# Two transformer layers with linear and causal attention and routed experts

A Trainium2 kernel in raw Bass, and a series of changes to it. Each change is traced through the code, then its result is given.

Each engine runs its own program of phases: normalisation and routing logits, attention, per-tile expert products, and a gather that adds the expert output back to `X`. Inside a phase, `steps` drives a software pipeline in which step `t` works on tile `t` at one stage and on earlier tiles at later stages, with two slots chosen by parity for buffers such as `xs`, `hs` and `ys`. In the expert phase SP loads rows and stores results, PE transposes and multiplies in PSUM banks, ACT evacuates and applies the activation, and DVE adds the biases. Ordering between engines comes from plain semaphores such as `s_route` and from `Count` semaphores, whose `start` gives a head count so that waits on negative tile indices pass. Pool scatters normalised rows into `sorted_x` and gathers from `sorted_y` with indirect DMAs.

## The inputs

The reference program's inputs, by name, type and shape:

~~~text
L0_attn_x: float32 [16, 512, 128]
L0_attn_Wq: float32 [128, 128]
L0_attn_bq: float32 [128]
L0_attn_Wk: float32 [128, 128]
L0_attn_bk: float32 [128]
L0_attn_Wv: float32 [128, 128]
L0_attn_bv: float32 [128]
L0_attn_Wo: float32 [128, 128]
L0_attn_bo: float32 [128]
L0_attn_R: float32 [8, 8]
L0_ffn_rms_w: float32 [128]
L0_ffn_gate_w: float32 [8, 128]
L0_ffn_W1: float32 [8, 128, 512]
L0_ffn_b1: float32 [8, 512]
L0_ffn_W2: float32 [8, 512, 128]
L0_ffn_b2: float32 [8, 128]
L1_attn_W_DQ: float32 [64, 8]
L1_attn_W_UQ: float32 [8, 64]
L1_attn_W_DKV: float32 [128, 8]
L1_attn_W_UKV: float32 [16, 128]
L1_attn_W_QR: float32 [64, 8]
L1_attn_W_KR: float32 [64, 8]
L1_attn_W_O: float32 [8, 8]
L1_attn_q_norm_w: float32 [8]
L1_attn_k_norm_w: float32 [8]
L1_ffn_centroids: float32 [8, 128]
L1_ffn_w1: float32 [8, 128, 512]
L1_ffn_b1: float32 [8, 512]
L1_ffn_w2: float32 [8, 512, 128]
L1_ffn_b2: float32 [8, 128]
L1_ffn_gamma: float32 [8, 128]
L1_ffn_beta: float32 [8, 128]
~~~

## The kernel

This version passes the check below. Parts that the changes do not touch are left out, as marked.

~~~python
from contextlib import ExitStack
import numpy as np
import concourse.bass as bass
from concourse import mybir
F32 = mybir.dt.float32
BF16 = mybir.dt.bfloat16
I32 = mybir.dt.int32
ALU = mybir.AluOpType
ACT = mybir.ActivationFunctionType
AX_X = mybir.AxisListType.X
P = 128
D = 128
SEQ = 512
BATCHES = 16
TPB = SEQ // P
TILES = BATCHES * TPB
HEADS = 16
HD = D // HEADS
PAIRS = HEADS // 2
QUADS = HEADS // 4
E = 8
F = 512
FC = F // P
SLOT_TILES = TILES + E
HEAD = 2
X_LOADS = 4
LOW = -1e30
PARTS = [(0, 0), (1, 0), (2, 0), (0, 1), (1, 1), (0, 2)]
K_STACK = len(PARTS) * HD
K_FULL = K_STACK + 3
ARENA = 17200
LN_EPS = 1e-5
RMS_EPS0 = 1e-6
RMS_EPS1 = 1.1920929e-07
FFN_EPS1 = 1e-5
def expert_of(eng, reg, table, tile):
    eng.reg_load(reg, table[0:1, bass.ds(tile, 1)])
    return eng.snap(reg, min_val=0, max_val=E - 1)
class Count:
    def __init__(self, handle, per, head=HEAD):
        self.handle, self.per, self.head = handle, per, head
    def at(self, k, c):
        return k * self.per + (self.per * self.head + c)
    def start(self, eng):
        eng.sem_inc(self.handle, self.per * self.head)
def steps(eng, items, depth, body, peel=0):
    begin = max(depth + depth % 2, peel)
    turns = (items - begin) // 2
    flags = lambda t: [0 <= t - s < items for s in range(depth + 1)]
    for t in range(begin):
        body(t, t % 2, t // 2, flags(t))
    if turns == 1:
        for u in range(2):
            body(begin + u, u, begin // 2, flags(begin + u))
    elif turns > 1:
        with eng.Fori(0, turns) as turn:
            for u in range(2):
                body(turn * 2 + (begin + u), u, turn + begin // 2, [True] * (depth + 1))
    for t in range(begin + 2 * turns, items + depth):
        body(t, t % 2, t // 2, flags(t))
def build(nc, x, Wq, bq, Wk, bk, Wv, bv, Wo, bo, R, rms_w, gate_w, W1, b1, W2, b2,
# ... lines 62 to 64 left out
    with ctx:
        def sb(name, shape, dt=F32):
            return ctx.enter_context(nc.sbuf_tensor(name, shape, dt))
        def sem(name):
            return ctx.enter_context(nc.semaphore(name))
        def count(name, per=1, head=HEAD):
            return Count(sem(name), per, head)
        bank = [ctx.enter_context(nc.psum_tensor(f"bank{i}", [P, 512], F32)) for i in range(8)]
        sorted_x = nc.dram_tensor("sorted_x", (SLOT_TILES * P, D), F32, kind="Internal").ap()
        sorted_y = nc.dram_tensor("sorted_y", (SLOT_TILES * P, D), F32, kind="Internal").ap()
        parts_d = [nc.dram_tensor(f"parts_d{u}", (P, 6, SEQ), BF16, kind="Internal").ap() for u in range(2)]
        mrow_d = [nc.dram_tensor(f"mrow_d{h}", (24, SEQ), BF16, kind="Internal").ap() for h in range(2)]
        X = sb("X", [P, TILES, D])
# ... lines 78 to 108 left out
        PROJ = sb("PROJ", [P, 4 * P])
        nrm8 = sb("nrm8", [HD, 2])
        kwbc = sb("kwbc", [P, HD])
        MV = sb("MV", [P, TILES, 2])
        RS = sb("RS", [P, TILES])
        R2 = sb("R2", [P, TILES])
        tmp64 = sb("tmp64", [P, 4, TILES])
        LG = sb("LG", [P, TILES, E])
# ... lines 117 to 122 left out
        EID = sb("EID", [P, SLOT_TILES], I32)
        POS = sb("POS", [P, TILES], I32)
        SC = sb("SC", [P, TILES])
# ... lines 126 to 134 left out
        def carve(n, dt=F32):
            a = at_[0]
            at_[0] += n
            assert at_[0] <= ARENA, at_[0]
            v = arena[:, a:a + n]
            return v if dt == F32 else v.bitcast(dt)
# ... lines 141 to 164 left out
        MX = carve(HEADS * TPB)
# ... lines 166 to 225 left out
        N_W = 16 * 25
        block = ctx.enter_context(nc.Block())
        @block.sync
        def _(sp):
            for c in counts_by_engine["sp"]:
                c.start(sp)
            small = [
# ... lines 233 to 239 left out
                (wsm[0:64, 0, HD:2 * HD], W_QR), (wsm[0:64, 0, 2 * HD:3 * HD], W_KR), (wsm[0:HD, 4, 0:HD], W_O),
                (nrm8[:, 0:1], q_norm_w.unsqueeze(1)), (kwbc[:, :], k_norm_w.partition_broadcast(P)),
                (b1L[0][:, :], b1.rearrange("e (c f) -> (e c) f", c=FC)),
            ]
            assert 16 * len(small) == N_W
            xt = x.rearrange("b (t p) d -> p (b t) d", p=P)
            n_x = TILES // X_LOADS
            def load_x(i):
                sp.dma_start(X[:, i * n_x:(i + 1) * n_x, :], xt[:, i * n_x:(i + 1) * n_x, :]).then_inc(s_x[i], 16)
# ... lines 249 to 254 left out
            zt = sorted_x.rearrange("(n p) d -> n p d", p=P)
            for n in range(SLOT_TILES // TPB):
                sp.dma_start(zt[n * TPB:(n + 1) * TPB].rearrange("t p d -> p t d"),
                             zeros512[:, :].rearrange("p (t d) -> p t d", t=TPB)).then_inc(s_zd, 16)
            for e in range(0, E, 2):
                sp.dma_start(W1s[:, e * F:(e + 2) * F].rearrange("p (e f) -> p e f", e=2),
                             W1[e:e + 2].rearrange("e d f -> d e f")).then_inc(s_wf0, 16)
                sp.dma_start(W2s[:, e * F:(e + 2) * F].rearrange("p (ec d) -> p ec d", ec=2 * FC),
                             W2[e:e + 2].rearrange("e (c p) d -> p (e c) d", p=P)).then_inc(s_wf0, 16)
            sp.dma_start(b2bc[:, :].rearrange("p (e d) -> p e d", e=E), b2.partition_broadcast(P)).then_inc(s_wf0, 16)
            def expert_io(l):
                for u in range(2):
                    sp.wait_ge(s_scat[l][u].handle, s_scat[l][u].at(BATCHES // 2 - 1, 64))
                def step(t, u, half, active):
                    if active[0]:
                        sp.wait_ge(cD[l]["d_T"].handle, cD[l]["d_T"].at(t - 2, 1))
                        sp.dma_start(xin[u], sorted_x[bass.ds(t * P, P), :]).then_inc(s_xin[l][u].handle, 16)
                    if active[4]:
                        w = u
                        sp.wait_ge(cD[l]["d_ys"].handle, cD[l]["d_ys"].at(t - 4, 1))
                        sp.dma_start(sorted_y[bass.ds((t - 4) * P, P), :], ys[w]).then_inc(s_yout[l][w].handle, 16)
                steps(sp, SLOT_TILES, 4, step)
            sp.wait_ge(cC["c_x"].handle, cC["c_x"].at(BATCHES - 1, 1))
            expert_io(0)
            sp.wait_ge(cD[0]["d_y"].handle, cD[0]["d_y"].at(SLOT_TILES - 1, 1))
            sp.wait_ge(cD[0]["d_ys"].handle, cD[0]["d_ys"].at(SLOT_TILES - 1, 1))
            for e in range(0, E, 2):
                sp.dma_start(W1s[:, e * F:(e + 2) * F].rearrange("p (e f) -> p e f", e=2),
                             w1[e:e + 2].rearrange("e d f -> d e f")).then_inc(s_wf1, 16)
                sp.dma_start(W2s[:, e * F:(e + 2) * F].rearrange("p (ec d) -> p ec d", ec=2 * FC),
                             w2[e:e + 2].rearrange("e (c p) d -> p (e c) d", p=P)).then_inc(s_wf1, 16)
            sp.dma_start(b2bc[:, :].rearrange("p (e d) -> p e d", e=E), fb2.partition_broadcast(P)).then_inc(s_wf1, 16)
            sp.dma_start(b1L[1][:, :], fb1.rearrange("e (c f) -> (e c) f", c=FC)).then_inc(s_wf1, 16)
            sp.wait_ge(s_one, 1)
            def attention_io(t, u, half, active):
                b, w = t - 1, (u + 1) % 2
                if active[0]:
# ... lines 292 to 297 left out
                def stack(h):
                    src = parts_d[u].rearrange("(pair par d) s t -> par s d pair t", par=2, d=HD)
                    for par in range(2):
                        for r, (pq, pk) in enumerate(PARTS):
                            rows = slice(64 * par + HD * r, 64 * par + HD * r + HD)
                            sp.dma_start(qst[u][rows, 4 * h:4 * h + 4, :], src[par][pq][:, 4 * h:4 * h + 4, :]) \
                                .then_inc(s_stack[u][h].handle, 16)
                            sp.dma_start(kst[u][rows, 4 * h:4 * h + 4, :], src[par][3 + pk][:, 4 * h:4 * h + 4, :]) \
                                .then_inc(s_stack[u][h].handle, 16)
                def mrows(k, w, h):
                    sp.wait_ge(cF["f_mTc"].handle, cF["f_mTc"].at(k, h + 1))
                    sp.wait_ge(s_mrl[h].handle, s_mrl[h].at(k - 1, 32))
                    sp.dma_start(mrow_d[h], mrowT[h][0:24, :]).then_inc(s_mrw[h].handle, 16)
                    sp.wait_ge(s_mrw[h].handle, s_mrw[h].at(k, 16))
                    src = mrow_d[h].rearrange("(s pair par) t -> par s pair t", pair=4, par=2)
                    for par in range(2):
                        rows = slice(64 * par + K_STACK, 64 * par + K_FULL)
                        sp.dma_start(qst[w][rows, 4 * h:4 * h + 4, :], src[par]).then_inc(s_mrl[h].handle, 16)
# ... lines 316 to 331 left out
            def store(t, u, half, active):
                sp.wait_ge(cG[1].handle, cG[1].at(t, 1))
                sp.dma_start(od[:, tiles_of(t), :], X[:, tiles_of(t), :]).then_inc(s_out, 16)
            steps(sp, BATCHES, 0, store)
            sp.wait_ge(s_out, 16 * BATCHES)
        @block.gpsimd
        def _(pool):
# ... lines 339 to 373 left out
            def scatter(l, k, u, half):
                pool.nop(nofuse=True)
                for t in range(TPB):
                    g.indirect_dma_start(sorted_x[:, :], bass.IndirectOffsetOnAxis(ap=idx[:, u, t:t + 1], axis=0),
                                         xr[:, u, t * D:(t + 1) * D], None).then_inc(s_scat[l][u].handle, 16)
            def scaled_rows(k, u):
                g.tensor_tensor(v3(xr[:, u, :], TPB), v3(xs[:, u, :], TPB),
                                R2[:, tiles_of(k)].unsqueeze(2).to_broadcast([P, TPB, D]), ALU.mult)
                return g.tensor_copy(idx[:, u, :], POS[:, tiles_of(k)])
            pool.wait_ge(s_route, 1)
            pool.wait_ge(s_zd, 16 * (SLOT_TILES // TPB))
            def layer0(t, u, half, active):
                pool.wait_ge(cC["c_xs"].handle, cC["c_xs"].at(t, 1))
                pool.wait_ge(s_scat[0][u].handle, s_scat[0][u].at(half - 1, 64))
                scaled_rows(t, u).then_inc(cC["c_xr"].handle, 1)
                pool.wait_ge(cC["c_xr"].handle, cC["c_xr"].at(t, 1))
                scatter(0, t, u, half)
            steps(pool, BATCHES, 0, layer0, 2)
            def gather(l):
                for u in range(2):
                    pool.wait_ge(s_yout[l][u].handle, s_yout[l][u].at(SLOT_TILES // 2 - 1, 16))
                    pool.wait_ge(s_scat[l][u].handle, s_scat[l][u].at(BATCHES // 2 - 1, 64))
                def step(t, u, half, active):
                    pool.wait_ge(cG[l].handle, cG[l].at(t - 2, 1))
                    pool.wait_ge(s_gat[l][u].handle, s_gat[l][u].at(half - 1, 64))
                    pool.nop(nofuse=True)
                    g.tensor_copy(idx[:, u, :], POS[:, tiles_of(t)]).then_inc(c_idx[l].handle, 1)
                    pool.wait_ge(c_idx[l].handle, c_idx[l].at(t, 1))
                    pool.nop(nofuse=True)
                    for j in range(TPB):
                        g.indirect_dma_start(yg[:, u, j * D:(j + 1) * D], None, sorted_y[:, :],
                                             bass.IndirectOffsetOnAxis(ap=idx[:, u, j:j + 1], axis=0)) \
                            .then_inc(s_gat[l][u].handle, 16)
# ... lines 407 to 416 left out
            def layer1(t, u, half, active):
# ... lines 418 to 424 left out
                if active[0]:
# ... lines 426 to 428 left out
                    g.tensor_tensor(X[:, tiles_of(t), :], X[:, tiles_of(t), :], v3(xs[:, u, :], TPB),
                                    ALU.add).then_inc(cF["f_xadd"].handle, 1)
                    pool.wait_ge(cF["f_xr"].handle, cF["f_xr"].at(t, 1))
                    scatter(1, t, u, half)
                    pool.wait_ge(cF["f_Ae"].handle, cF["f_Ae"].at(t, 5))
                    pool.wait_ge(cF["f_ms"].handle, cF["f_ms"].at(t - 1, 1))
                    qk = raw[:, :, 0:256]
                    g.tensor_tensor(v3(sq, TPB), qk, qk, ALU.mult).then_inc(cF["f_sq"].handle, 1)
                    pool.wait_ge(cF["f_kn0"].handle, cF["f_kn0"].at(t, 1))
                    k3 = kn.rearrange("p (n d) -> p n d", d=HD)
# ... lines 439 to 455 left out
        def _(dve):
# ... lines 457 to 460 left out
            def tt(out, a, b, op):
                return v.tensor_tensor(out, a, b, op)
# ... lines 463 to 494 left out
            def stats_of_batch(k):
                for t in range(TPB):
                    v.bn_stats(st6[:, t, :], X[:, k * TPB + t, :])
                dve.drain()
                for t in range(TPB):
                    v.bn_aggr(mv4[:, t, :], st6[:, t, :])
                dve.drain()
                return v.tensor_copy(MV[:, tiles_of(k), :], mv4[:, :, :])
            n_sqrt = [0]
            def rsqrt64(dst, src):
                dve.drain()
                v.tensor_copy(tmp64[:, 0, :], src).then_inc(s_stat, 1)
                n_sqrt[0] += 1
                dve.wait_ge(s_sq, n_sqrt[0])
                v.reciprocal(dst, tmp64[:, 1, :])
                dve.drain()
                tt(tmp64[:, 2, :], dst, dst, ALU.mult)
                dve.drain()
                tt(tmp64[:, 2, :], tmp64[:, 2, :], src, ALU.mult)
                dve.drain()
                v.tensor_scalar(tmp64[:, 2, :], tmp64[:, 2, :], -0.5, 1.5, ALU.mult, ALU.add)
                dve.drain()
                tt(dst, dst, tmp64[:, 2, :], ALU.mult)
                dve.drain()
            def norms(eps2):
                dve.drain()
                v.tensor_scalar(tmp64[:, 3, :], MV[:, :, 1], LN_EPS, None, ALU.add)
                rsqrt64(RS[:, :], tmp64[:, 3, :])
                tt(tmp64[:, 3, :], RS[:, :], RS[:, :], ALU.mult)
                dve.drain()
                tt(tmp64[:, 3, :], tmp64[:, 3, :], MV[:, :, 1], ALU.mult)
                dve.drain()
                v.tensor_scalar(tmp64[:, 3, :], tmp64[:, 3, :], eps2, None, ALU.add)
                rsqrt64(R2[:, :], tmp64[:, 3, :])
            def normalize(k, u):
                for t in range(TPB):
                    ins = v.tensor_scalar(xs[:, u, t * D:(t + 1) * D], X[:, k * TPB + t, :],
                                          MV[:, k * TPB + t, 0:1], RS[:, bass.ds(k * TPB + t, 1)],
                                          ALU.subtract, ALU.mult)
                return ins
            def logits(l):
                c = cB[l]
                def step(t, u, half, active):
                    if active[0]:
                        dve.wait_ge(c["b_T"].handle, c["b_T"].at(t - 2, 1))
                        normalize(t, u).then_inc(c["b_xs"].handle, 1)
                    if active[1]:
                        w = (u + 1) % 2
                        dve.wait_ge(c["b_lg"].handle, c["b_lg"].at(t - 1, 1))
                        v.tensor_copy(LG[:, tiles_of(t - 1), :],
                                      v3(bank[2 + w][:, 0:TPB * E], TPB)).then_inc(c["b_lgc"].handle, 1)
                steps(dve, BATCHES, 1, step)
            n_pe = [0]
            def route(l):
                dve.drain()
                if l == 0:
                    tt(LG[:, :, :], LG[:, :, :], R2[:, :].unsqueeze(2).to_broadcast([P, TILES, E]), ALU.mult)
                    dve.drain()
                m = tmp64[:, 0, :]
                v.tensor_reduce(m, LG[:, :, :], AX_X, ALU.max)
                dve.drain()
                bc = lambda a: a.unsqueeze(2).to_broadcast([P, TILES, E])
                t3 = lambda i: rt[:, i, :].rearrange("p (t e) -> p t e", e=E)
                tt(t3(0), LG[:, :, :], bc(m), ALU.is_ge)
                dve.drain()
                tt(t3(0), t3(0), iotaE[:, :].unsqueeze(1).to_broadcast([P, TILES, E]), ALU.mult)
                dve.drain()
                v.tensor_reduce(tmp64[:, 1, :], t3(0), AX_X, ALU.max)
                if l == 0:
                    tt(t3(1), LG[:, :, :], bc(m), ALU.subtract)
                    dve.drain()
                    v.tensor_copy(t3(2), t3(1)).then_inc(s_rt_dv, 1)
# ... lines 567 to 632 left out
            def attention0(t, u, half, active):
# ... lines 634 to 639 left out
                if active[1]:
                    dve.wait_ge(c["c_qkv"].handle, c["c_qkv"].at(t - 1, 1))
                    dve.wait_ge(c["c_kv"].handle, c["c_kv"].at(t - 3 + 0, 1))
                    tt(v3(v_s[w], TPB), v3(bank[3][:, :], TPB),
                       bvo[:, 0, :].unsqueeze(1).to_broadcast([P, TPB, D]), ALU.add).then_inc(c["c_v"].handle, 1)
                if active[2]:
                    k = t - 2
                    dve.wait_ge(c["c_exp"].handle, c["c_exp"].at(k, 1))
                    q3 = qp.rearrange("p (n d) -> p n d", d=HD)
                    v.tensor_reduce(qs, q3, AX_X, ALU.add)
                    dve.drain()
                    v.tensor_scalar(qs, qs, 1e-8, None, ALU.add)
                    dve.drain()
                    v.reciprocal(qr, qs)
                    dve.drain()
                    dve.wait_ge(c["c_qzT"].handle, c["c_qzT"].at(k - 1, 1))
                    tt(qz.rearrange("p (n d) -> p n d", d=HD), q3,
                       qr.unsqueeze(2).to_broadcast([P, TPB * HEADS, HD]), ALU.mult).then_inc(c["c_qz"].handle, 1)
                    dve.wait_ge(c["c_kv"].handle, c["c_kv"].at(k, 1))
                    tt(kvm, bank[7][:, 0:P], blk[:, :], ALU.mult).then_inc(c["c_kvm"].handle, 1)
                    dve.wait_ge(c["c_qzT"].handle, c["c_qzT"].at(k, 1))
                    v.tensor_copy(qzT, bank[6][:, :]).then_inc(c["c_qzTc"].handle, 1)
                    dve.wait_ge(c["c_kvo"].handle, c["c_kvo"].at(k, 1))
                    v.tensor_copy(kvo, bank[7][:, P:2 * P]).then_inc(c["c_kvoc"].handle, 1)
                    dve.wait_ge(c["c_o"].handle, c["c_o"].at(k, 1))
                    tt(v3(ot, TPB), v3(bank[0][:, :], TPB),
                       bvo[:, 1, :].unsqueeze(1).to_broadcast([P, TPB, D]), ALU.add)
                    dve.drain()
                    tt(X[:, tiles_of(k), :], X[:, tiles_of(k), :], v3(ot, TPB), ALU.add) \
                        .then_inc(c["c_x"].handle, 1)
            steps(dve, BATCHES, 2, attention0)
            def experts(l):
                c = cD[l]
                def step(t, u, half, active):
                    if active[1]:
                        k, w = t - 1, (u + 1) % 2
                        e = expert_of(dve, dve_e, EID, k)
                        dve.wait_ge(c["d_hT"].handle, c["d_hT"].at(k, 1))
                        dve.wait_ge(c["d_ha"].handle, c["d_ha"].at(k - 2, 1))
                        tt(v3(hb[w], FC), v3(bank[3 + w][:, :], FC),
                           b1T[:, bass.ds(e * FC, FC)].unsqueeze(2).to_broadcast([P, FC, P]), ALU.add) \
                            .then_inc(c["d_hb"].handle, 1)
                    if active[3]:
                        k, w = t - 3, (u + 1) % 2
                        dve.wait_ge(c["d_y"].handle, c["d_y"].at(k, 1))
                        dve.wait_ge(s_yout[l][w].handle, s_yout[l][w].at(half + u - 3, 16))
                        e = expert_of(dve, dve_e, EID, k)
                        tt(ys[w], bank[5 + w][:, 0:D], b2bc[:, bass.ds(e * D, D)], ALU.add) \
                            .then_inc(c["d_ys"].handle, 1)
                steps(dve, SLOT_TILES, 3, step)
            def combine(l, with_stats):
                def step(t, u, half, active):
                    dve.wait_ge(s_gat[l][u].handle, s_gat[l][u].at(half, 64))
                    if l == 1:
                        dve.wait_ge(cF["f_fin"].handle, cF["f_fin"].at(t, 1))
                    for j in range(TPB):
                        ins = v.scalar_tensor_tensor(out=X[:, t * TPB + j, :], in0=yg[:, u, j * D:(j + 1) * D],
                                                     scalar=SC[:, bass.ds(t * TPB + j, 1)], op0=ALU.mult,
                                                     in1=X[:, t * TPB + j, :], op1=ALU.add)
                    ins.then_inc(cG[l].handle, 1)
                    if with_stats:
                        dve.drain()
                        stats_of_batch(t)
                steps(dve, BATCHES, 0, step)
            experts(0)
            combine(0, True)
# ... lines 706 to 709 left out
            dve.wait_ge(s_set_pe, 4)
            v.tensor_copy(rt[:, 0, 0:E * FC], bank[1][:, 0:E * FC])
            dve.drain()
            tt(b1T[:, :], rt[:, 0, 0:E * FC], bank[2][:, 0:E * FC], ALU.add)
            for e in range(E):
                ins = v.tensor_scalar(W1s[:, e * F:(e + 1) * F], W1s[:, e * F:(e + 1) * F],
                                      gbT[:, e:e + 1], None, ALU.mult)
            ins.then_inc(s_f1, 1)
            s_items = [(h, qt) for h in range(HEADS) for qt in range(TPB)]
            def attention1(t, u, half, active):
# ... lines 720 to 722 left out
                def at(name, i, n):
                    dve.wait_ge(c[name].handle, c[name].at(i, n))
                def maximum(n):
                    h, qt = s_items[n]
                    width = (qt + 1) * P
                    at("f_S", b, n + 1)
                    at("f_mx", b, n - 1)
                    dve.nop(nofuse=True)
                    v.tensor_tensor_reduce(out=junk[:, n % 2, 0:width], in0=bank[n % 2][:, 0:width],
                                           in1=maskS[:, SEQ - width:], scale=1.0, scalar=3 * LOW,
                                           op0=ALU.add, op1=ALU.max, accum_out=MX[:, qt * HEADS + h:qt * HEADS + h + 1]) \
                        .then_inc(c["f_mx"].handle, 1)
                def max_parts(h):
# ... lines 736 to 747 left out
                    dve.drain()
                    tt(mp[:, :, 2, :], r[1], mp[:, :, 1, :], ALU.subtract).then_inc(c["f_mp"].handle, 1)
                def prepare(n):
                    if n == 0:
# ... lines 752 to 754 left out
                    if n == 20:
                        at("f_sq", a, 1)
                        v.tensor_reduce(ms, sq.rearrange("p (n d) -> p n d", d=HD), AX_X, ALU.add)
                        dve.drain()
                        v.tensor_scalar(ms, ms, 1.0 / HD, RMS_EPS1, ALU.mult, ALU.add).then_inc(c["f_ms"].handle, 1)
                    if n == 26:
                        at("f_ln", a, 1)
# ... lines 762 to 776 left out
                    if n in (40, 46):
# ... lines 778 to 781 left out
                        if i == 0:
                            v.scalar_tensor_tensor(out=r1[:, 0, :], in0=src, scalar=vecs[:, 3:4], op0=ALU.mult,
                                                   in1=parts[:, 0, :], op1=ALU.subtract).then_inc(c["f_r1"].handle, 1)
                        else:
                            tt(r1[:, 1, :], src, parts[:, 3, :], ALU.subtract).then_inc(c["f_r1"].handle, 1)
                def normalized_output(qd):
                    at("f_OT", k, qd + 1)
                    o4 = bank[7][:, :].rearrange("p (t j r) -> p t j r", t=TPB, r=32)
                    v.reciprocal(rden.rearrange("p (t j) -> p t j", t=TPB), o4[:, :, :, HD])
                    dve.drain()
                    if qd == 0:
                        at("f_fin", k - 1, 1)
                    tt(att.rearrange("p (t g j d) -> p t g j d", t=TPB, g=QUADS, d=HD)[:, :, qd],
                       o4[:, :, :, 0:HD], rden.rearrange("p (t j) -> p t j", t=TPB).unsqueeze(3)
                       .to_broadcast([P, TPB, 4, HD]), ALU.mult).then_inc(c["f_att"].handle, 1)
                for n in range(64):
                    if active[0]:
# ... lines 799 to 813 left out
        def _(act):
# ... lines 815 to 817 left out
            def root(n):
                act.wait_ge(s_stat, n)
                s.activation(tmp64[:, 1, :], tmp64[:, 0, :], ACT.Sqrt).then_inc(s_sq, 1)
            def transposed(l):
                c = cB[l]
                def step(t, u, half, active):
                    act.wait_ge(c["b_T"].handle, c["b_T"].at(t, 1))
                    act.wait_ge(c["b_lg"].handle, c["b_lg"].at(t - 2, 1))
                    s.copy(xT[:, u, :], bank[u][:, :]).then_inc(c["b_xT"].handle, 1)
                steps(act, BATCHES, 0, step)
            root(1)
            root(2)
# ... lines 830 to 832 left out
            def attention0(t, u, half, active):
                c = cC
                if active[0]:
                    act.wait_ge(c["c_T"].handle, c["c_T"].at(t, 1))
                    act.wait_ge(c["c_qkv"].handle, c["c_qkv"].at(t - 1, 1))
                    s.copy(xT[:, 0, :], bank[0][:, :]).then_inc(c["c_xT"].handle, 1)
                    act.wait_ge(c["c_qkv"].handle, c["c_qkv"].at(t, 1))
                    act.wait_ge(c["c_proj"].handle, c["c_proj"].at(t - 1, 1))
                    s.activation(qT, bank[1][:, :], ACT.Identity, bias=vecs[:, 0:1])
                    s.activation(qsq, bank[1][:, :], ACT.Square, bias=vecs[:, 0:1])
                    s.activation(kT, bank[2][:, :], ACT.Identity, bias=vecs[:, 1:2])
                    s.activation(ksq, bank[2][:, :], ACT.Square, bias=vecs[:, 1:2]).then_inc(c["c_qk"].handle, 1)
                if active[1]:
                    k = t - 1
                    act.wait_ge(c["c_proj"].handle, c["c_proj"].at(k, 1))
                    act.wait_ge(c["c_kv"].handle, c["c_kv"].at(k - 1, 1))
                    act.wait_ge(c["c_qz"].handle, c["c_qz"].at(k - 1, 1))
                    s.activation(kp, bank[5][:, :], ACT.Exp)
                    s.activation(qp, bank[4][:, :], ACT.Exp).then_inc(c["c_exp"].handle, 1)
            steps(act, BATCHES, 1, attention0)
            def experts(l, func):
                c = cD[l]
                def step(t, u, half, active):
                    if active[0]:
                        act.wait_ge(c["d_T"].handle, c["d_T"].at(t, 1))
                        act.wait_ge(c["d_h"].handle, c["d_h"].at(t - 2, 1))
                        s.copy(xinT[u], bank[0][:, u * P:u * P + P]).then_inc(c["d_xT"].handle, 1)
                        act.wait_ge(c["d_h"].handle, c["d_h"].at(t, 1))
                        act.wait_ge(c["d_hT"].handle, c["d_hT"].at(t - 2, 1))
                        s.copy(hs[u], bank[1 + u][:, :]).then_inc(c["d_hs"].handle, 1)
                    if active[1]:
                        k, w = t - 1, (u + 1) % 2
                        act.wait_ge(c["d_hb"].handle, c["d_hb"].at(k, 1))
                        act.wait_ge(c["d_y"].handle, c["d_y"].at(k - 2, 1))
                        s.activation(ha[w], hb[w], func).then_inc(c["d_ha"].handle, 1)
                steps(act, SLOT_TILES, 1, step)
            experts(0, ACT.Silu)
            root(3)
            root(4)
            transposed(1)
            act.wait_ge(s_rt_dv, 3)
            s.activation(tmp64[:, 2, :], tmp64[:, 2, :], ACT.Exp, scale=-1.0).then_inc(s_rt_ac, 1)
            act.wait_ge(s_route, 2)
            def attention1(t, u, half, active):
                c = cF
                a, b, k = t, t - 1, t - 2
                w = (u + 1) % 2
                def at(name, i, n):
                    act.wait_ge(c[name].handle, c[name].at(i, n))
                def prepare(n):
                    if n == 1:
                        at("f_A", a, 1)
                        at("f_A", a - 1, 5)
                        s.copy(xT[:, 0, :], bank[6][:, :]).then_inc(c["f_Ae"].handle, 1)
                    if n in (4, 7, 10, 13):
                        j = (n - 4) // 3
                        at("f_A", a, j + 2)
                        if j == 0:
                            at("f_kn", a - 1, 1)
                            at("f_qn", a - 1, 1)
                            at("f_va", a - 1, 1)
                        s.copy(raw[:, j, :], bank[6][:, 0:384])
                        s.copy(vst[:, j, :], bank[6][:, 384:512]).then_inc(c["f_Ae"].handle, 1)
                    if n == 23:
                        at("f_ms", a, 1)
# ... lines 898 to 900 left out
                    if n in (39, 45):
# ... lines 902 to 907 left out
                        else:
                            s.copy(parts[:, 3, :], bank[6][:, :]).then_inc(cF["f_p1"].handle, 1)
                    if n == 50:
                        at("f_r1", a, 2)
                        s.copy(parts[:, 1, :], r1[:, 0, :])
                        s.copy(parts[:, 4, :], r1[:, 1, :]).then_inc(c["f_p2"].handle, 1)
                def max_rows(h):
                    at("f_mT", b, h + 1)
                    act.wait_ge(s_mrw[h].handle, s_mrw[h].at(b - 1, 16))
                    s.copy(mrowT[h][0:24, :], bank[7][:, 0:256].bitcast(BF16)[0:24, :]) \
                        .then_inc(c["f_mTc"].handle, 1)
# ... lines 919 to 935 left out
            def evacuate_output(act, at, k, qd):
                at("f_PV", k, 16 * qd + 16)
                at("f_OT", k, qd)
                s.copy(OTs, bank[4 + qd % 2][:, :]).then_inc(cF["f_O"].handle, 1)
            steps(act, BATCHES, 2, attention1)
            experts(1, ACT.Relu)
        @block.tensor
        def _(pe):
# ... lines 944 to 946 left out
            pe_e = [pe.alloc_register(f"pe_expert{i}") for i in range(2)]
            def product(out, lhsT, rhs, start=True, stop=True, skip=False):
                return mm(out, lhsT, rhs, start=start, stop=stop, skip_group_check=skip)
            def transpose(out, in_, n=P):
                return nc.tensor.transpose(out, in_, ident[0:n, 0:n])
# ... lines 952 to 964 left out
            product(bank[2][:, P:P + HD], wsm[0:HD, 1, :], Rn[:, :])
            product(bank[2][:, 136:137], wsm[0:HD, 1, :], nrm8[:, 0:1]).then_inc(s_set_pe, 1)
            pe.wait_ge(s_set_dv, 3)
            product(bank[3][:, P:2 * P], wrep[:, 2, :], wrep[:, 3, :])
            product(bank[3][:, 2 * P:3 * P], wrep[0:64, 5, :], wrep[0:64, 4, :])
            product(bank[3][:, 3 * P:4 * P], wrep[:, 2, :], wrep[:, 7, :])
            product(bank[3][:, 0:P], wrep[0:64, 0, :], wrep[0:64, 1, :]).then_inc(s_set_pe, 1)
            def logits(l):
                c = cB[l]
                def step(t, u, half, active):
                    if active[0]:
                        pe.wait_ge(c["b_xs"].handle, c["b_xs"].at(t, 1))
                        pe.wait_ge(c["b_xT"].handle, c["b_xT"].at(t - 2, 1))
                        for j in range(TPB):
                            ins = transpose(bank[u][:, j * P:(j + 1) * P], xs[:, u, j * D:(j + 1) * D])
                        ins.then_inc(c["b_T"].handle, 1)
                    if active[1]:
                        k, w = t - 1, (u + 1) % 2
                        pe.wait_ge(c["b_xT"].handle, c["b_xT"].at(k, 1))
                        pe.wait_ge(c["b_lgc"].handle, c["b_lgc"].at(k - 2, 1))
                        for j in range(TPB):
                            ins = product(bank[2 + w][:, j * E:(j + 1) * E], xT[:, w, j * P:(j + 1) * P], glT[:, l, :])
                        ins.then_inc(c["b_lg"].handle, 1)
                steps(pe, BATCHES, 1, step)
            def route(l):
                pe.wait_ge(s_rt_dv, 2 * l + 2)
                oh = ohE[:, :, :].rearrange("p e t -> p (e t)")
                product(bank[0][:, :], onesb[:, :], oh)
                product(bank[1][:, :], tri[:, :], oh).then_inc(s_rt_pe, 1)
            pe.wait_ge(s_set_dv, 4)
            logits(0)
            route(0)
            pe.wait_ge(s_route, 1)
            def attention0(t, u, half, active):
# ... lines 999 to 1013 left out
                if active[1]:
# ... lines 1015 to 1017 left out
                    for bk_, a, b in ((4, qT, qsq), (5, kT, ksq)):
                        for j in range(TPB):
                            cols = slice(j * P, (j + 1) * P)
                            product(bank[bk_][:, cols], a[:, cols], Rblk[:, :], stop=False)
                            ins = product(bank[bk_][:, cols], b[:, cols], sqblk[:, :], start=False)
                    ins.then_inc(c["c_proj"].handle, 1)
                if active[2]:
# ... lines 1025 to 1028 left out
                    for j in range(TPB):
                        cols = slice(j * P, (j + 1) * P)
                        ins = product(bank[7][:, 0:P], v_s[w][:, cols], kp[:, cols], start=(j == 0), stop=(j == TPB - 1))
                    ins.then_inc(c["c_kv"].handle, 1)
                    pe.wait_ge(c["c_qz"].handle, c["c_qz"].at(k, 1))
# ... lines 1034 to 1037 left out
                    pe.wait_ge(c["c_kvm"].handle, c["c_kvm"].at(k, 1))
                    product(bank[7][:, P:2 * P], kvm, wT[:, 3, :]).then_inc(c["c_kvo"].handle, 1)
                    pe.wait_ge(c["c_kvoc"].handle, c["c_kvoc"].at(k, 1))
                    pe.wait_ge(c["c_qzTc"].handle, c["c_qzTc"].at(k, 1))
                    if active[0]:
                        pe.wait_ge(c["c_xT"].handle, c["c_xT"].at(t, 1))
                    for j in range(TPB):
                        ins = product(bank[0][:, j * P:(j + 1) * P], qzT[:, j * P:(j + 1) * P], kvo)
                    ins.then_inc(c["c_o"].handle, 1)
            steps(pe, BATCHES, 2, attention0)
            def experts(l):
                c = cD[l]
                def step(t, u, half, active):
                    w = (u + 1) % 2
                    if active[0]:
                        pe.wait_ge(s_xin[l][u].handle, s_xin[l][u].at(half, 16))
                        pe.wait_ge(c["d_xT"].handle, c["d_xT"].at(t - 2, 1))
                        transpose(bank[0][:, u * P:u * P + P], xin[u]).then_inc(c["d_T"].handle, 1)
                    if active[3]:
                        k = t - 3
                        e = expert_of(pe, pe_e[1], EID, k)
                        pe.wait_ge(c["d_ha"].handle, c["d_ha"].at(k, 1))
                        pe.wait_ge(c["d_ys"].handle, c["d_ys"].at(k - 2, 1))
                        for j in range(FC):
                            ins = product(bank[5 + w][:, 0:D], ha[w][:, j * P:(j + 1) * P],
                                          W2s[:, bass.ds(e * (FC * D) + j * D, D)], start=(j == 0), stop=(j == FC - 1))
                        ins.then_inc(c["d_y"].handle, 1)
                    if active[0]:
                        e = expert_of(pe, pe_e[0], EID, t)
                        pe.wait_ge(c["d_xT"].handle, c["d_xT"].at(t, 1))
                        pe.wait_ge(c["d_hs"].handle, c["d_hs"].at(t - 2, 1))
                        product(bank[1 + u][:, :], xinT[u], W1s[:, bass.ds(e * F, F)]).then_inc(c["d_h"].handle, 1)
                    if active[1]:
                        k = t - 1
                        pe.wait_ge(c["d_hs"].handle, c["d_hs"].at(k, 1))
                        pe.wait_ge(c["d_hb"].handle, c["d_hb"].at(k - 2, 1))
                        for j in range(FC):
                            ins = transpose(bank[3 + w][:, j * P:(j + 1) * P], hs[w][:, j * P:(j + 1) * P])
                        ins.then_inc(c["d_hT"].handle, 1)
                steps(pe, SLOT_TILES, 3, step)
            pe.wait_ge(cC["c_x"].handle, cC["c_x"].at(BATCHES - 1, 1))
            experts(0)
            logits(1)
            route(1)
            pe.wait_ge(s_route, 2)
            pe.wait_ge(s_wf1, 16 * 10)
            transpose(bank[1][:, 0:E * FC], b1L[1][:, :], E * FC)
            for e in range(E):
                for j in range(FC):
                    ins = product(bank[2][:, e * FC + j:e * FC + j + 1], W1s[:, e * F + j * P:e * F + (j + 1) * P],
                                  gbT[:, E + e:E + e + 1])
            ins.then_inc(s_set_pe, 1)
            pe.wait_ge(s_f1, 1)
            s_items = [(h, qt) for h in range(HEADS) for qt in range(TPB)]
            def attention1(t, u, half, active):
# ... lines 1093 to 1095 left out
                def at(name, i, n):
                    pe.wait_ge(c[name].handle, c[name].at(i, n))
                def prepare(n):
                    if n == 0:
                        at("f_xs", a, 1)
                        at("f_r1", a - 1, 2)
                        for j in range(TPB):
                            ins = transpose(bank[6][:, j * P:(j + 1) * P], xs[:, u, j * D:(j + 1) * D])
                        ins.then_inc(c["f_A"].handle, 1)
                    if n in (3, 6, 9, 12):
                        j = n // 3 - 1
                        at("f_Ae", a, j + 1)
                        product(bank[6][:, :], xT[:, 0, j * P:(j + 1) * P], PROJ[:, :]).then_inc(c["f_A"].handle, 1)
                    if n in (38, 44):
                        if n == 38:
# ... lines 1111 to 1120 left out
                def score(n):
                    h, qt = s_items[n]
                    r = slice(64 * (h % 2), 64 * (h % 2) + K_STACK)
                    if n in (0, 32):
                        pe.wait_ge(s_stack[w][n // 32].handle, s_stack[w][n // 32].at(half + u - 1, 384))
                    at("f_mx", b, n - 1)
                    product(bank[n % 2][:, 0:(qt + 1) * P], qst[w][r, h // 2, qt * P:(qt + 1) * P],
                            kst[w][r, h // 2, 0:(qt + 1) * P]).then_inc(c["f_S"].handle, 1)
                def score_T(n):
                    pair, kt, par = n // 8, (n % 8) // 2, n % 2
                    r = slice(64 * par, 64 * par + K_FULL)
                    if n in (0, 32):
                        pe.wait_ge(s_mrl[n // 32].handle, s_mrl[n // 32].at(k, 32))
                    at("f_P", k, n - 1)
                    wide = SEQ - kt * P
                    product(bank[2 + par][:, 0:wide], kst[u][r, pair, kt * P:(kt + 1) * P],
                            qst[u][r, pair, kt * P:SEQ], stop=False)
                    product(bank[2 + par][:, 0:P], identb[:, :], maskT[:, :], start=False).then_inc(c["f_ST"].handle, 1)
                def values(n):
                    pair, kt, par = n // 8, (n % 8) // 2, n % 2
# ... lines 1141 to 1153 left out
                def output_T(qd):
                    at("f_O", k, qd + 1)
                    at("f_att", k, qd)
                    if qd == 0:
                        at("f_mTc", k, 2)
                    elif active[1]:
                        at("f_mTc", b, 1)
                    for j in range(TPB):
                        ins = transpose(bank[7][:, j * P:(j + 1) * P], OTs[:, j * P:(j + 1) * P])
                    ins.then_inc(c["f_OT"].handle, 1)
                def max_rows(h):
                    at("f_mp", b, h + 1)
                    at("f_mTc", b - 1 + h, 2 - h)
                    if active[2]:
                        at("f_att", k, 1 if h == 0 else 4)
                    mp = mparts[:, 96 * h:96 * h + 96].rearrange("p (q s) -> p q s", q=TPB)
                    pb = bank[7][:, 0:256].bitcast(BF16)
                    for q in range(TPB):
                        ins = nc.tensor.transpose(pb[0:24, q * P:(q + 1) * P], mp[:, q, :], identb[:, :])
                    ins.then_inc(c["f_mT"].handle, 1)
# ... lines 1174 to 1195 left out
_INS = ['L0_attn_x', 'L0_attn_Wq', 'L0_attn_bq', 'L0_attn_Wk', 'L0_attn_bk', 'L0_attn_Wv', 'L0_attn_bv', 'L0_attn_Wo',
# ... lines 1197 to 1200 left out
def kernel(**inputs):
# ... lines 1202 to 1206 left out
    for name in _INS:
        a = np.ascontiguousarray(inputs[name])
        arrays[f"in_{name}"] = a
        args.append(nc.dram_tensor(f"in_{name}", a.shape, mybir.dt.from_np(a.dtype), kind="ExternalInput").ap())
    args.append(nc.dram_tensor("out_x", (BATCHES, SEQ, D), F32, kind="ExternalOutput").ap())
# ... lines 1212 to 1215 left out
~~~

## The check

Each version is built for the chip and then run in the instruction-level simulator with its race detector on. The run must end, and the outputs must be finite and agree with the reference within bounds. A version can fail by a data race (a PSUM bank conflict among them), a semaphore race, a deadlock, NaN or inf, wrong values, a read of memory that it has not written, or a refusal by the build. The simulator fills memory that was never written with NaN and refuses most reads of bytes that still belong to an earlier tile.

## Change 1, to the kernel above

~~~diff
--- before.py
+++ after.py
@@ -269,11 +269,11 @@
                     if active[0]:
                         sp.wait_ge(cD[l]["d_T"].handle, cD[l]["d_T"].at(t - 2, 1))
                         sp.dma_start(xin[u], sorted_x[bass.ds(t * P, P), :]).then_inc(s_xin[l][u].handle, 16)
-                    if active[4]:
-                        w = u
-                        sp.wait_ge(cD[l]["d_ys"].handle, cD[l]["d_ys"].at(t - 4, 1))
-                        sp.dma_start(sorted_y[bass.ds((t - 4) * P, P), :], ys[w]).then_inc(s_yout[l][w].handle, 16)
-                steps(sp, SLOT_TILES, 4, step)
+                    if active[5]:
+                        w = (u + 1) % 2
+                        sp.wait_ge(cD[l]["d_ys"].handle, cD[l]["d_ys"].at(t - 5, 1))
+                        sp.dma_start(sorted_y[bass.ds((t - 5) * P, P), :], ys[w]).then_inc(s_yout[l][w].handle, 16)
+                steps(sp, SLOT_TILES, 5, step)
             sp.wait_ge(cC["c_x"].handle, cC["c_x"].at(BATCHES - 1, 1))
             expert_io(0)
             sp.wait_ge(cD[0]["d_y"].handle, cD[0]["d_y"].at(SLOT_TILES - 1, 1))
~~~

The change moves the `sorted_y` store in `expert_io` one step later, so that step `t` waits for `d_ys` of tile `t - 5` and sends `ys[(u + 1) % 2]`, with depth 5. Two things are to be checked: whether the waits on `d_T`, `d_ys` and `s_yout` form no cycle, and whether `ys[w]` and `s_yout[l][w]` are the slots of tile `t - 5` in every step.

In step `t`, SP waits for `d_T` of tile `t - 2` and for `d_ys` of tile `t - 5`; PE and DVE produce both in their own step `t - 2`. DVE in step `t` waits for the store of tile `t - 5`, which SP sends in step `t`. PE in step `t` needs SP's load of tile `t`, and from DVE only `d_ys` of `t - 5` and `d_hb` of `t - 3`, both of step `t - 2`. PE's wait for `d_xT` of tile `t` follows the transpose that ACT's copy needs. SP therefore leans only on earlier steps, and no cycle closes.

Tile `t - 5` has parity `(u + 1) % 2`, the slot in which DVE wrote it. DVE's index `half + u - 3` gives 0 on slot 1 at step 6, which is tile 1, and 1 on slot 0 at step 7, which is tile 2: tile `t - 5` both times. Depth 5 peels 6 steps, loops 33 times over two, and drains to step 76. That makes 72 stores, 36 per slot, as `gather` expects.

Verdict: it passes the check.

Result: the version passed the check.

## Change 2, to the kernel above

~~~diff
--- before.py
+++ after.py
@@ -527,11 +527,10 @@
                 v.tensor_scalar(tmp64[:, 3, :], tmp64[:, 3, :], eps2, None, ALU.add)
                 rsqrt64(R2[:, :], tmp64[:, 3, :])
             def normalize(k, u):
-                for t in range(TPB):
-                    ins = v.tensor_scalar(xs[:, u, t * D:(t + 1) * D], X[:, k * TPB + t, :],
-                                          MV[:, k * TPB + t, 0:1], RS[:, bass.ds(k * TPB + t, 1)],
-                                          ALU.subtract, ALU.mult)
-                return ins
+                over = lambda a: a.to_broadcast([P, TPB, D])
+                tt(v3(xs[:, u, :], TPB), X[:, tiles_of(k), :], over(MV[:, tiles_of(k), 0:1]), ALU.subtract)
+                dve.drain()
+                return tt(v3(xs[:, u, :], TPB), v3(xs[:, u, :], TPB), over(RS[:, tiles_of(k)].unsqueeze(2)), ALU.mult)
             def logits(l):
                 c = cB[l]
                 def step(t, u, half, active):
~~~

The change replaces the four `tensor_scalar` calls in `normalize` with a broadcast subtract into `xs`, a drain, and an in-place broadcast multiply. Two things are to be checked: whether the broadcast views of `MV` and `RS` give each of the `TPB` tiles its own mean and scale, and whether the multiply reads `xs` only after the subtract has written it.

`stats_of_batch` takes `X[:, k * TPB + t, :]` into `mv4[:, t, :]` and copies the four rows to `MV[:, tiles_of(k), :]`, so `tiles_of(k)` names tiles `k * TPB` to `k * TPB + 3`. `MV[:, tiles_of(k), 0:1]` is four by one per partition, and `RS[:, tiles_of(k)].unsqueeze(2)` has the same shape. `to_broadcast([P, TPB, D])` repeats only the last dimension, 128 times. Element `(t, d)` meets the mean and the scale of column `k * TPB + t`, the columns the removed loop named.

Both `tt` calls run on DVE with `dve.drain()` between them. The Trainium skill's PSUM page says that a drain waits for the engine to go fully idle, so all 512 columns are written before the multiply starts. The multiply reads each element and writes it back at the same position. In `logits`, the wait for `b_T` of `t - 2` stands before the subtract, so PE has finished with slot `u`. `normalize` returns the multiply, which carries the `b_xs` increment that PE awaits.

Verdict: it passes the check.

Result: the version passed the check.

## Change 3, on top of change 1

~~~diff
--- before.py
+++ after.py
@@ -671,22 +671,22 @@
             def experts(l):
                 c = cD[l]
                 def step(t, u, half, active):
-                    if active[1]:
-                        k, w = t - 1, (u + 1) % 2
+                    if active[2]:
+                        k = t - 2
                         e = expert_of(dve, dve_e, EID, k)
                         dve.wait_ge(c["d_hT"].handle, c["d_hT"].at(k, 1))
                         dve.wait_ge(c["d_ha"].handle, c["d_ha"].at(k - 2, 1))
-                        tt(v3(hb[w], FC), v3(bank[3 + w][:, :], FC),
+                        tt(v3(hb[u], FC), v3(bank[3 + u][:, :], FC),
                            b1T[:, bass.ds(e * FC, FC)].unsqueeze(2).to_broadcast([P, FC, P]), ALU.add) \
                             .then_inc(c["d_hb"].handle, 1)
-                    if active[3]:
-                        k, w = t - 3, (u + 1) % 2
+                    if active[4]:
+                        k = t - 4
+                        e = expert_of(dve, dve_e, EID, k)
                         dve.wait_ge(c["d_y"].handle, c["d_y"].at(k, 1))
-                        dve.wait_ge(s_yout[l][w].handle, s_yout[l][w].at(half + u - 3, 16))
-                        e = expert_of(dve, dve_e, EID, k)
-                        tt(ys[w], bank[5 + w][:, 0:D], b2bc[:, bass.ds(e * D, D)], ALU.add) \
+                        dve.wait_ge(s_yout[l][u].handle, s_yout[l][u].at(half - 3, 16))
+                        tt(ys[u], bank[5 + u][:, 0:D], b2bc[:, bass.ds(e * D, D)], ALU.add) \
                             .then_inc(c["d_ys"].handle, 1)
-                steps(dve, SLOT_TILES, 3, step)
+                steps(dve, SLOT_TILES, 4, step)
             def combine(l, with_stats):
                 def step(t, u, half, active):
                     dve.wait_ge(s_gat[l][u].handle, s_gat[l][u].at(half, 64))
@@ -853,19 +853,21 @@
             def experts(l, func):
                 c = cD[l]
                 def step(t, u, half, active):
+                    w = (u + 1) % 2
                     if active[0]:
                         act.wait_ge(c["d_T"].handle, c["d_T"].at(t, 1))
                         act.wait_ge(c["d_h"].handle, c["d_h"].at(t - 2, 1))
-                        s.copy(xinT[u], bank[0][:, u * P:u * P + P]).then_inc(c["d_xT"].handle, 1)
-                        act.wait_ge(c["d_h"].handle, c["d_h"].at(t, 1))
-                        act.wait_ge(c["d_hT"].handle, c["d_hT"].at(t - 2, 1))
-                        s.copy(hs[u], bank[1 + u][:, :]).then_inc(c["d_hs"].handle, 1)
+                        s.copy(xinT[u], bank[7 * u][:, 0:P]).then_inc(c["d_xT"].handle, 1)
                     if active[1]:
-                        k, w = t - 1, (u + 1) % 2
+                        act.wait_ge(c["d_h"].handle, c["d_h"].at(t - 1, 1))
+                        act.wait_ge(c["d_hT"].handle, c["d_hT"].at(t - 3, 1))
+                        s.copy(hs[w], bank[1 + w][:, :]).then_inc(c["d_hs"].handle, 1)
+                    if active[2]:
+                        k = t - 2
                         act.wait_ge(c["d_hb"].handle, c["d_hb"].at(k, 1))
                         act.wait_ge(c["d_y"].handle, c["d_y"].at(k - 2, 1))
-                        s.activation(ha[w], hb[w], func).then_inc(c["d_ha"].handle, 1)
-                steps(act, SLOT_TILES, 1, step)
+                        s.activation(ha[u], hb[u], func).then_inc(c["d_ha"].handle, 1)
+                steps(act, SLOT_TILES, 2, step)
             experts(0, ACT.Silu)
             root(3)
             root(4)
@@ -1052,29 +1054,30 @@
                     if active[0]:
                         pe.wait_ge(s_xin[l][u].handle, s_xin[l][u].at(half, 16))
                         pe.wait_ge(c["d_xT"].handle, c["d_xT"].at(t - 2, 1))
-                        transpose(bank[0][:, u * P:u * P + P], xin[u]).then_inc(c["d_T"].handle, 1)
-                    if active[3]:
-                        k = t - 3
+                        transpose(bank[7 * u][:, 0:P], xin[u]).then_inc(c["d_T"].handle, 1)
+                    if active[4]:
+                        k = t - 4
                         e = expert_of(pe, pe_e[1], EID, k)
                         pe.wait_ge(c["d_ha"].handle, c["d_ha"].at(k, 1))
                         pe.wait_ge(c["d_ys"].handle, c["d_ys"].at(k - 2, 1))
                         for j in range(FC):
-                            ins = product(bank[5 + w][:, 0:D], ha[w][:, j * P:(j + 1) * P],
+                            ins = product(bank[5 + u][:, 0:D], ha[u][:, j * P:(j + 1) * P],
                                           W2s[:, bass.ds(e * (FC * D) + j * D, D)], start=(j == 0), stop=(j == FC - 1))
                         ins.then_inc(c["d_y"].handle, 1)
-                    if active[0]:
-                        e = expert_of(pe, pe_e[0], EID, t)
-                        pe.wait_ge(c["d_xT"].handle, c["d_xT"].at(t, 1))
-                        pe.wait_ge(c["d_hs"].handle, c["d_hs"].at(t - 2, 1))
-                        product(bank[1 + u][:, :], xinT[u], W1s[:, bass.ds(e * F, F)]).then_inc(c["d_h"].handle, 1)
                     if active[1]:
                         k = t - 1
+                        e = expert_of(pe, pe_e[0], EID, k)
+                        pe.wait_ge(c["d_xT"].handle, c["d_xT"].at(k, 1))
+                        pe.wait_ge(c["d_hs"].handle, c["d_hs"].at(k - 2, 1))
+                        product(bank[1 + w][:, :], xinT[w], W1s[:, bass.ds(e * F, F)]).then_inc(c["d_h"].handle, 1)
+                    if active[2]:
+                        k = t - 2
                         pe.wait_ge(c["d_hs"].handle, c["d_hs"].at(k, 1))
                         pe.wait_ge(c["d_hb"].handle, c["d_hb"].at(k - 2, 1))
                         for j in range(FC):
-                            ins = transpose(bank[3 + w][:, j * P:(j + 1) * P], hs[w][:, j * P:(j + 1) * P])
+                            ins = transpose(bank[3 + u][:, j * P:(j + 1) * P], hs[u][:, j * P:(j + 1) * P])
                         ins.then_inc(c["d_hT"].handle, 1)
-                steps(pe, SLOT_TILES, 3, step)
+                steps(pe, SLOT_TILES, 4, step)
             pe.wait_ge(cC["c_x"].handle, cC["c_x"].at(BATCHES - 1, 1))
             experts(0)
             logits(1)
~~~

The change moves the later expert stages on PE, ACT and DVE one step later and places the input transposes in `bank[0]` and `bank[7]`. Two things are to be checked: whether every reuse of a slot of `xinT`, `hs`, `hb`, `ha` and `ys` follows its last read, and whether the shifted waits, together with the store in `expert_io`, form no cycle.

Tiles `t - 2` and `t - 4` have parity `u`, and tile `t - 1` has parity `w`. ACT writes `xinT[u]` for tile `t` after `d_h` of `t - 2`, PE's read of that slot, and `hs[w]` for `t - 1` after `d_hT` of `t - 3`. DVE writes `hb[u]` for `t - 2` after `d_ha` of `t - 4`. ACT writes `ha[u]` for `t - 2` after `d_y` of `t - 4`. For `ys[u]`, index `half - 3` is tile `2 * (half - 3) + u = t - 6`, two before `t - 4`. Every reuse follows the read two tiles earlier. PE's waits for `d_xT` of `t - 2`, `d_hs` of `t - 3`, `d_hb` of `t - 4` and `d_ys` of `t - 6` do the same for its banks, and the input transposes of tiles `t` and `t - 1` lie in different banks.

In step `t`, SP waits for PE's step `t - 2` and for `d_ys` of `t - 5`, DVE's step `t - 1`. PE waits for SP's load of `t`, ACT's step `t - 1` or earlier, and DVE's `t - 2`. DVE waits for PE's step `t`, ACT's `t - 2`, and the store sent in SP's step `t - 1`. ACT waits for PE and DVE of step `t`. Same-step waits run SP, PE, DVE, ACT, and all others point back, so no circle closes.

Verdict: it passes the check.

Result: the version passed the check.

## Change 4, on top of change 3

~~~diff
--- before.py
+++ after.py
@@ -527,11 +527,10 @@
                 v.tensor_scalar(tmp64[:, 3, :], tmp64[:, 3, :], eps2, None, ALU.add)
                 rsqrt64(R2[:, :], tmp64[:, 3, :])
             def normalize(k, u):
-                for t in range(TPB):
-                    ins = v.tensor_scalar(xs[:, u, t * D:(t + 1) * D], X[:, k * TPB + t, :],
-                                          MV[:, k * TPB + t, 0:1], RS[:, bass.ds(k * TPB + t, 1)],
-                                          ALU.subtract, ALU.mult)
-                return ins
+                over = lambda a: a.to_broadcast([P, TPB, D])
+                tt(v3(xs[:, u, :], TPB), X[:, tiles_of(k), :], over(MV[:, tiles_of(k), 0:1]), ALU.subtract)
+                dve.drain()
+                return tt(v3(xs[:, u, :], TPB), v3(xs[:, u, :], TPB), over(RS[:, tiles_of(k)].unsqueeze(2)), ALU.mult)
             def logits(l):
                 c = cB[l]
                 def step(t, u, half, active):
@@ -857,7 +856,7 @@
                     if active[0]:
                         act.wait_ge(c["d_T"].handle, c["d_T"].at(t, 1))
                         act.wait_ge(c["d_h"].handle, c["d_h"].at(t - 2, 1))
-                        s.copy(xinT[u], bank[7 * u][:, 0:P]).then_inc(c["d_xT"].handle, 1)
+                        s.copy(xinT[u], bank[0][:, u * P:u * P + P]).then_inc(c["d_xT"].handle, 1)
                     if active[1]:
                         act.wait_ge(c["d_h"].handle, c["d_h"].at(t - 1, 1))
                         act.wait_ge(c["d_hT"].handle, c["d_hT"].at(t - 3, 1))
@@ -1054,7 +1053,7 @@
                     if active[0]:
                         pe.wait_ge(s_xin[l][u].handle, s_xin[l][u].at(half, 16))
                         pe.wait_ge(c["d_xT"].handle, c["d_xT"].at(t - 2, 1))
-                        transpose(bank[7 * u][:, 0:P], xin[u]).then_inc(c["d_T"].handle, 1)
+                        transpose(bank[0][:, u * P:u * P + P], xin[u]).then_inc(c["d_T"].handle, 1)
                     if active[4]:
                         k = t - 4
                         e = expert_of(pe, pe_e[1], EID, k)
~~~

The change rewrites `normalize` as two broadcast `tensor_tensor` calls around a drain, and puts the expert input transposes into two column ranges of `bank[0]`. Two things are to be checked: whether the multiply in `normalize` reads `xs` only after the subtract has written it, and whether PE's transpose into `bank[0]` is ordered against ACT's copy of the other column range to `xinT`.

In `normalize` the subtract writes `xs[:, u, :]`, then `dve.drain()` stands before the multiply that reads the same view in place. The drain holds the multiply until DVE is idle, and the `b_xs` increment rides on the multiply, so that read follows the write.

PE's input transposes now write `bank[0][:, u * P:u * P + P]`: tile 0 to columns 0-127 and tile 1 to columns 128-255, on all 128 partitions. In step 0 only `active[0]` is set, so PE issues tile 0's transpose and enters step 1. There the transpose of tile 1 waits for its load and for `d_xT` at index `-1`; `at(-1, 1)` equals the count that `start` gave. PE waits for `d_xT` of tile 0 only afterwards, at the `W1s` product. ACT's copy of tile 0 out of `bank[0]` waits for `d_T` of tile 0, not of tile 1.

Neither side waits for the other. The Trainium skill's PSUM page forbids two engines on one bank and quadrant together, even at disjoint columns, so the copy and the transpose collide.

Verdict: it fails with a data race.

Result: the version failed with a data race.

~~~text
PsumBankConflict: PSUM bank conflict (core 0): Activation READ(bank0) and the earlier PE WRITE(bank0) both use PSUM bank 0, partitions 0-31, and nothing orders them: the earlier instruction is PE instruction #774 and engine Activation is only synchronized with PE instructions through #773. Two engines may not access one 2048-byte PSUM bank within the same 32-partition quadrant at the same time, reads included and whether or not their bytes overlap (here partitions 0-127 on PE and 0-127 on Activation): the bank is one single-ported RAM per partition and the hardware does not arbitrate. On trn2 the NEFF runs to completion and NRT reports TRAINIUM_NC_ERROR_TYPE_PSUM_COLLISION (NRT_EXEC_COMPLETED_WITH_ERR, code 1004), a colliding read can return corrupted data and a colliding Activation or DVE write is mostly dropped; measured for every pairing of a PE write, an Activation read or write and a DVE read or write in one block, clean across quadrants and across banks. Order the two with a semaphore wait, or put them on different banks. (neuron-cc's scheduler fences such pairs, in a pass concourse does not run; Tile serializes the accesses to each PSUM bank.)
[cut]
~~~

## Change 5, to the kernel above

~~~diff
--- before.py
+++ after.py
@@ -676,17 +676,17 @@
                         e = expert_of(dve, dve_e, EID, k)
                         dve.wait_ge(c["d_hT"].handle, c["d_hT"].at(k, 1))
                         dve.wait_ge(c["d_ha"].handle, c["d_ha"].at(k - 2, 1))
-                        tt(v3(hb[w], FC), v3(bank[3 + w][:, :], FC),
+                        tt(v3(hb[u], FC), v3(bank[3 + u][:, :], FC),
                            b1T[:, bass.ds(e * FC, FC)].unsqueeze(2).to_broadcast([P, FC, P]), ALU.add) \
                             .then_inc(c["d_hb"].handle, 1)
-                    if active[3]:
-                        k, w = t - 3, (u + 1) % 2
+                    if active[4]:
+                        k = t - 4
+                        e = expert_of(dve, dve_e, EID, k)
                         dve.wait_ge(c["d_y"].handle, c["d_y"].at(k, 1))
-                        dve.wait_ge(s_yout[l][w].handle, s_yout[l][w].at(half + u - 3, 16))
-                        e = expert_of(dve, dve_e, EID, k)
-                        tt(ys[w], bank[5 + w][:, 0:D], b2bc[:, bass.ds(e * D, D)], ALU.add) \
+                        dve.wait_ge(s_yout[l][u].handle, s_yout[l][u].at(half - 3, 16))
+                        tt(ys[u], bank[5 + u][:, 0:D], b2bc[:, bass.ds(e * D, D)], ALU.add) \
                             .then_inc(c["d_ys"].handle, 1)
-                steps(dve, SLOT_TILES, 3, step)
+                steps(dve, SLOT_TILES, 4, step)
             def combine(l, with_stats):
                 def step(t, u, half, active):
                     dve.wait_ge(s_gat[l][u].handle, s_gat[l][u].at(half, 64))
~~~

The change makes DVE's `experts` use `hb[u]` and `bank[3 + u]` for the bias add, and moves the `ys` add to tile `t - 4` with index `u` at depth 4. Two things are to be checked: whether `hb[u]` and `bank[3 + u]` are the slots of tile `t - 1`, and whether the `s_yout` wait at `half - 3` covers the last store from `ys[u]`.

For `k = t - 1` PE fills `bank[3 + w]` and ACT reads `hb[w]`. DVE now reads `bank[3 + u]` and writes `hb[u]`, the slots of tile `t - 2`. Its guard `d_ha` at `k - 2` covers tile `t - 3`, while ACT's last reader of `hb[u]` is tile `t - 2`. As long as PE has a product for tile `t`, it first awaits `d_xT` of `t`, which ACT issues behind that reader.

In step 72 `active[0]` is off and that link is gone. DVE waits for `d_hT` of tile 71, and PE's transposes for `d_hs` of tile 71. ACT issues that copy in step 71 and only then the activation of tile 70, which reads `hb[0]`. DVE, with `u = 0`, writes `hb[0]` after `d_ha` of tile 69, not of tile 70, so the write races with the read.

The `s_yout` place holds: index `half - 3` on slot `u` is tile `t - 6`, the store before `t - 4`. The wrong bank also yields wrong values from step 1, but values are compared only after the end.

Verdict: it fails with a data race.

Result: the version failed with a data race.

~~~text
RaceCondition: Single-core race (core 0)
WRITE(arena) without proper synchronization with prior op READ(arena) which is Activation instruction #346, but this WRITE is only synchronized with Activation instructions through #345.
Prior Instruction I-9184 : ACT Activation wait:S[d_y_l0]>=R[Activation_tmp_9181] out=[dt.float32@arena_set+2560:[[17200, 128], [1, 512]]] in=[dt.float32@arena_set+1536:[[17200, 128], [1, 512]], 0, 1, 0] func=ActivationFunctionType.Silu  update:S[d_ha_l0]++1
Current Instruction I-3546 : DVE TensorTensor out=[dt.float32@arena_set+1536:[[17200, 128], [1, 512]]] in=[dt.float32@bank3_set:[[512, 128], [1, 512]], dt.float32@b1T_set:R[DVE_tmp_3551][[32, 128], [1, 4], [0, 128]]] op=AluOpType.add  update:S[d_hb_l0]++1
~~~

## Change 6, on top of change 3

~~~diff
--- before.py
+++ after.py
@@ -527,11 +527,10 @@
                 v.tensor_scalar(tmp64[:, 3, :], tmp64[:, 3, :], eps2, None, ALU.add)
                 rsqrt64(R2[:, :], tmp64[:, 3, :])
             def normalize(k, u):
-                for t in range(TPB):
-                    ins = v.tensor_scalar(xs[:, u, t * D:(t + 1) * D], X[:, k * TPB + t, :],
-                                          MV[:, k * TPB + t, 0:1], RS[:, bass.ds(k * TPB + t, 1)],
-                                          ALU.subtract, ALU.mult)
-                return ins
+                over = lambda a: a.to_broadcast([P, TPB, D])
+                tt(v3(xs[:, u, :], TPB), X[:, tiles_of(k), :], over(MV[:, tiles_of(k), 0:1]), ALU.subtract)
+                dve.drain()
+                return tt(v3(xs[:, u, :], TPB), v3(xs[:, u, :], TPB), over(RS[:, tiles_of(k)].unsqueeze(2)), ALU.mult)
             def logits(l):
                 c = cB[l]
                 def step(t, u, half, active):
@@ -1061,17 +1060,16 @@
                         pe.wait_ge(c["d_ha"].handle, c["d_ha"].at(k, 1))
                         pe.wait_ge(c["d_ys"].handle, c["d_ys"].at(k - 2, 1))
                         for j in range(FC):
-                            ins = product(bank[5 + u][:, 0:D], ha[u][:, j * P:(j + 1) * P],
+                            ins = product(bank[5 + w][:, 0:D], ha[w][:, j * P:(j + 1) * P],
                                           W2s[:, bass.ds(e * (FC * D) + j * D, D)], start=(j == 0), stop=(j == FC - 1))
                         ins.then_inc(c["d_y"].handle, 1)
+                    if active[0]:
+                        e = expert_of(pe, pe_e[0], EID, t)
+                        pe.wait_ge(c["d_xT"].handle, c["d_xT"].at(t, 1))
+                        pe.wait_ge(c["d_hs"].handle, c["d_hs"].at(t - 2, 1))
+                        product(bank[1 + u][:, :], xinT[u], W1s[:, bass.ds(e * F, F)]).then_inc(c["d_h"].handle, 1)
                     if active[1]:
                         k = t - 1
-                        e = expert_of(pe, pe_e[0], EID, k)
-                        pe.wait_ge(c["d_xT"].handle, c["d_xT"].at(k, 1))
-                        pe.wait_ge(c["d_hs"].handle, c["d_hs"].at(k - 2, 1))
-                        product(bank[1 + w][:, :], xinT[w], W1s[:, bass.ds(e * F, F)]).then_inc(c["d_h"].handle, 1)
-                    if active[2]:
-                        k = t - 2
                         pe.wait_ge(c["d_hs"].handle, c["d_hs"].at(k, 1))
                         pe.wait_ge(c["d_hb"].handle, c["d_hb"].at(k - 2, 1))
                         for j in range(FC):
~~~

The change rewrites `normalize` with broadcast `tensor_tensor` calls and, on PE in `experts`, alters the tiles of the `W1s` product and the `hs` transposes and the slots of the `W2s` product. Two things are to be checked: whether `ha[w]` and `bank[5 + w]` are the slots of tile `t - 4`, and whether `hs[u]` and `bank[3 + u]` are the slots of tile `t - 1`.

Tile `t - 4` has parity `u`. ACT writes `ha[u]` for tile `t - 2`, also parity `u`, and DVE reads `bank[5 + u]` for tile `t - 4`. PE takes `ha[w]` and `bank[5 + w]`, the slots of the neighbouring tile. This is a fault, but `active[4]` first holds in step 4, and an earlier step already breaks.

ACT puts tile `t - 1` in `hs[w]`, and DVE in step `t` reads tile `t - 2` from `bank[3 + u]`, hence tile 0 from `bank[3]`. PE in step 1 writes tile 0 to `bank[4]`, reading `hs[1]`; in step 2 it writes tile 1 to `bank[3]`.

Before that write PE awaits `d_hb` at index `-1`, where `at(-1, 1)` equals the count that `start` gave. Its latest waits on ACT are `d_xT` of tile 2 and `d_hs` of tile 1, which ACT issues in step 2 before it awaits `d_hb` of tile 0, and SP's load of tile 2 awaits `d_T` of tile 0. DVE's read of `bank[3]` for tile 0 is released by `d_hT` of tile 0, from step 1. PE's write never waits for that read, so both can use `bank[3]` at once.

Verdict: it fails with a data race.

Result: the version failed with a data race.

~~~text
PsumBankConflict: PSUM bank conflict (core 0): PE WRITE(bank3) and the earlier DVE READ(bank3) both use PSUM bank 3, partitions 0-31, and nothing orders them: the earlier instruction is DVE instruction #457 and engine PE is only synchronized with DVE instructions through #456. Two engines may not access one 2048-byte PSUM bank within the same 32-partition quadrant at the same time, reads included and whether or not their bytes overlap (here partitions 0-127 on DVE and 0-127 on PE): the bank is one single-ported RAM per partition and the hardware does not arbitrate. On trn2 the NEFF runs to completion and NRT reports TRAINIUM_NC_ERROR_TYPE_PSUM_COLLISION (NRT_EXEC_COMPLETED_WITH_ERR, code 1004), a colliding read can return corrupted data and a colliding Activation or DVE write is mostly dropped; measured for every pairing of a PE write, an Activation read or write and a DVE read or write in one block, clean across quadrants and across banks. Order the two with a semaphore wait, or put them on different banks. (neuron-cc's scheduler fences such pairs, in a pass concourse does not run; Tile serializes the accesses to each PSUM bank.)
[cut]
~~~
